# A change to a kernel

A Trainium2 kernel in raw Bass. Each change is traced through the code before it is run; then its result is given, and at the end why.

## The inputs

From the reference program:

~~~python
kernel_name = 'mk_decoder_preln_d2_seqx_r8_0bd736'
~~~

The reference program's inputs, by name, type and shape:

~~~text
x: float32 [16, 256, 128]
ctx_512: float32 [16, 64, 64]
L0_attn_in_proj_w: float32 [512, 128]
L0_attn_conv_w: float32 [256, 1, 4]
L0_attn_conv_b: float32 [256]
L0_attn_x_proj_w: float32 [40, 256]
L0_attn_dt_proj_w: float32 [256, 8]
L0_attn_dt_proj_b: float32 [256]
L0_attn_A_log: float32 [256, 16]
L0_attn_D: float32 [256]
L0_attn_out_proj_w: float32 [128, 256]
L0_attn_gate_w: float32 [8, 128]
L0_attn_w1: float32 [8, 512, 128]
L0_attn_w2: float32 [8, 128, 512]
L0_xattn_Wk: float32 [128, 128]
L0_xattn_bk: float32 [128]
L0_xattn_Wq: float32 [128, 128]
L0_xattn_bq: float32 [128]
L0_xattn_Wv: float32 [128, 128]
L0_xattn_bv: float32 [128]
L0_xattn_Wck: float32 [64, 128]
L0_xattn_bck: float32 [128]
L0_xattn_Wcq: float32 [128, 128]
L0_xattn_bcq: float32 [128]
L0_xattn_Wcv: float32 [64, 128]
L0_xattn_bcv: float32 [128]
L0_xattn_Wp: float32 [128, 128]
L0_xattn_bp: float32 [128]
L0_ffn_clip_x: float32 [1]
L0_ffn_clip_down: float32 [1]
L0_ffn_w_gate: float32 [352, 128]
L0_ffn_w_up: float32 [352, 128]
L0_ffn_w_down: float32 [128, 352]
L1_attn_w_in: float32 [128, 128]
L1_attn_w_out: float32 [128, 128]
L1_attn_w_gate: float32 [128, 128]
L1_attn_b_gate: float32 [128]
L1_attn_log_decay: float32 [64]
L1_attn_frequency: float32 [64]
L1_attn_coupling: float32 [4, 16, 16]
L1_attn_w_mlp1: float32 [512, 128]
L1_attn_b_mlp1: float32 [512]
L1_attn_w_mlp2: float32 [128, 512]
L1_attn_b_mlp2: float32 [128]
L1_attn_ln1_g: float32 [128]
L1_attn_ln1_b: float32 [128]
L1_attn_ln2_g: float32 [128]
L1_attn_ln2_b: float32 [128]
L1_xattn_ln1_g: float32 [128]
L1_xattn_ln1_b: float32 [128]
L1_xattn_ln2_g: float32 [128]
L1_xattn_ln2_b: float32 [128]
L1_xattn_a1_wq: float32 [16, 128, 32]
L1_xattn_a1_wk: float32 [16, 128, 32]
L1_xattn_a1_wv: float32 [16, 128, 32]
L1_xattn_a1_li1_w: float32 [512, 128]
L1_xattn_a1_li1_b: float32 [128]
L1_xattn_a1_lnx_g: float32 [128]
L1_xattn_a1_lnx_b: float32 [128]
L1_xattn_a1_lny_g: float32 [128]
L1_xattn_a1_lny_b: float32 [128]
L1_xattn_a1_ln3_g: float32 [128]
L1_xattn_a1_ln3_b: float32 [128]
L1_xattn_a1_li2_w: float32 [128, 512]
L1_xattn_a1_li2_b: float32 [512]
L1_xattn_a1_li3_w: float32 [512, 128]
L1_xattn_a1_li3_b: float32 [128]
L1_xattn_a2_wq: float32 [16, 128, 32]
L1_xattn_a2_wk: float32 [16, 64, 32]
L1_xattn_a2_wv: float32 [16, 64, 32]
L1_xattn_a2_li1_w: float32 [512, 128]
L1_xattn_a2_li1_b: float32 [128]
L1_xattn_a2_lnx_g: float32 [128]
L1_xattn_a2_lnx_b: float32 [128]
L1_xattn_a2_lny_g: float32 [64]
L1_xattn_a2_lny_b: float32 [64]
L1_xattn_a2_ln3_g: float32 [128]
L1_xattn_a2_ln3_b: float32 [128]
L1_xattn_a2_li2_w: float32 [128, 512]
L1_xattn_a2_li2_b: float32 [512]
L1_xattn_a2_li3_w: float32 [512, 128]
L1_xattn_a2_li3_b: float32 [128]
L1_ffn_Wr: float32 [8, 128]
L1_ffn_W1: float32 [8, 512, 128]
L1_ffn_W2: float32 [8, 128, 256]
~~~

## The kernel

This version passes the check below. Parts that the changes do not touch are left out, as marked.

~~~python
import itertools
import math
from contextlib import ExitStack
import concourse.bass as bass
from concourse import mybir
F32 = mybir.dt.float32
BF16 = mybir.dt.bfloat16
I32 = mybir.dt.int32
U32 = mybir.dt.uint32
ACT = mybir.ActivationFunctionType
ALU = mybir.AluOpType
AX_X = mybir.AxisListType.X
P = 128
NB, L = 16, 256
NT = NB * L // P
TB = L // P
C = 128
EPS = 1e-5
HOLES, BLANKS = 17, 16
def wait(eng, sem, value):
    if isinstance(value, int) and value <= 0:
        return
    eng.wait_ge(sem, value)
def turns(eng, n, first=1, last=0):
    for t in range(min(first, n)):
        yield t
# ... lines 27 to 31 left out
class Steps:
    def __init__(self, eng, sem):
        self.eng, self.sem = eng, sem
        self.base, self.n = 0, 0
        self.turn, self.per_turn, self.origin, self.peeled = None, None, None, 0
    def begin(self, turn):
        if isinstance(turn, int):
            if self.origin is None:
                self.base += self.n
            else:
                assert self.n == self.per_turn or self.n == 0, (self.n, self.per_turn)
                self.base = self.origin + turn * self.per_turn if not isinstance(self.turn, int) else self.base + self.n
            self.peeled = turn + 1
        else:
            if self.origin is None:
                self.per_turn = self.n
                self.base += self.n
                self.origin = self.base - self.peeled * self.per_turn
            assert self.n == self.per_turn, (self.n, self.per_turn)
            self.base = self.origin + turn * self.per_turn
        self.turn, self.n = turn, 0
    def done(self, ins):
        self.n += 1
        ins.then_inc(self.sem, 1)
    def sync(self):
        self.eng.wait_ge(self.sem, self.base + self.n)
    def do(self, ins):
        self.done(ins)
        self.sync()
    def hold(self, cell):
        self.sync()
        self.done(self.eng.tensor_tensor(cell[:, 1:2], cell[:, 0:1], cell[:, 0:1], ALU.add))
class Scope:
# ... lines 65 to 71 left out
    def sb(self, name, shape, dt=F32):
        return self.ctx.enter_context(self.nc.sbuf_tensor(self.prefix + name, shape, dt))
    def ps(self, name, shape, dt=F32):
        return self.ctx.enter_context(self.nc.psum_tensor(self.prefix + name, shape, dt))
    def sem(self, name):
        self.sems.append(self.nc.alloc_semaphore(name=self.prefix + name))
        return self.sems[-1]
def load_all(sp, sem, pairs):
    for dst, src in pairs:
        sp.dma_start(dst, src).then_inc(sem, 16)
    return 16 * len(pairs)
class Norm:
    def __init__(self, sc, tag, tiles):
# ... lines 85 to 90 left out
        self.var_ready = sc.sem(tag + "var_ready")
        self.rstd_ready = sc.sem(tag + "rstd_ready")
        self.power_ready = sc.sem(tag + "power_ready")
# ... lines 94 to 103 left out
    def stats(self, nc, ve, st, turn, src):
# ... lines 105 to 107 left out
        for t in range(self.tiles):
            st.done(nc.vector.bn_stats(self.stat[:, t, 0:6], src(t)))
        st.hold(self.cell)
        for t in range(self.tiles):
            st.done(nc.vector.bn_aggr(self.stat[:, t, 6:8], self.stat[:, t, 0:6]))
        st.sync()
        nc.vector.tensor_scalar(self.var[:], self.stat[:, :, 7:8], EPS, None, ALU.add).then_inc(self.var_ready, 1)
    def scaled(self, nc, ve, st, turn, src, dst):
        ve.wait_ge(self.rstd_ready, turn + 1)
        for t in range(self.tiles):
            st.done(nc.vector.tensor_scalar(dst(t), src(t), self.stat[:, t, 6:7], self.rstd[:, t, 0:1],
                                            ALU.subtract, ALU.mult))
def identity(nc, eng, ident, sem):
    eng.memset(ident, 0.0).then_inc(sem, 1)
    eng.wait_ge(sem, 1)
    eng.affine_select(out=ident, in_=ident, compare_op=ALU.not_equal, fill=1.0, base=0,
                      pattern=[[-1, ident.shape[-1]]], channel_multiplier=1).then_inc(sem, 1)
def layout1(i, np):
    w1 = i["L0_attn_w1"].reshape(8, 4, P, C)
    inp, xp = i["L0_attn_in_proj_w"], i["L0_attn_x_proj_w"]
    return {
# ... lines 129 to 135 left out
        "s1_xp_dt": xp[0:8].T.reshape(2, P, 8).transpose(1, 0, 2),
        "s1_dt": i["L0_attn_dt_proj_w"].T,
        "s1_dtb": i["L0_attn_dt_proj_b"].reshape(2, P).T,
        "s1_alog": i["L0_attn_A_log"].reshape(2, P, 16).transpose(1, 0, 2),
# ... lines 140 to 145 stand in the diff
    TAPS = 4
    with ExitStack() as ctx:
        sc = Scope(nc, ctx, "s1_")
        win = sc.sb("win", [P, 512])
# ... lines 150 to 198 left out
        names = ("weights", "zeroed", "selected", "setup", "step", "h_ready", "xn_ready", "ss_ready", "rr_ready", "turned",
# ... lines 200 to 203 left out
        S = {n: sc.sem(n) for n in names}
        block = ctx.enter_context(nc.Block())
        def rows(buf, t):
            return buf[:, TB * t:TB * t + TB, :] if isinstance(t, int) else buf[:, bass.ds(t * TB, TB), :]
        def row(buf, t, g):
# ... lines 209 to 217 left out
        LOADED = 16 * 13
        @block.sync
        def _(sp):
            pairs = [(conv[:, k, :], dram["s1_conv"][k:k + 1, :].to_broadcast([P, 256])) for k in range(TAPS)]
            pairs += [(win[:], dram["s1_win"]), (convb[:], dram["s1_convb"]), (xp_bc[:], dram["s1_xp_bc"]),
# ... lines 223 to 228 stand in the diff
            pool.memset(xnT[:, 0:TAPS - 1], 0.0).then_inc(S["zeroed"], 1)
            for c in range(2):
                pool.memset(decay[c][:, :, 0:1], 0.0).then_inc(S["zeroed"], 1)
            pool.wait_ge(S["zeroed"], 4)
            for q in range(3):
                pool.affine_select(out=sel[32 * q:32 * q + 32], in_=sel[32 * q:32 * q + 32],
                                   compare_op=ALU.not_equal, fill=1.0, base=0, pattern=[[-1, 32], [0, P]],
                                   channel_multiplier=1).then_inc(S["selected"], 1)
# ... lines 237 to 248 left out
            def size(t):
                pool.wait_ge(S["ss_ready"], t + 1)
                wait(pool, S["xn_ready"], t)
                st.done(nc.gpsimd.tensor_tensor(rr[:], ss[:], norm.power[:, :, 0], ALU.pow))
                st.hold(spare)
                nc.gpsimd.tensor_scalar(rr[:], rr[:], 1e12, math.sqrt(C), ALU.min, ALU.mult).then_inc(S["rr_ready"], 1)
            def split(t, s):
# ... lines 256 to 258 left out
                st.done(nc.gpsimd.tensor_tensor(bcr[:], bc[:], bc3[s][0:32, :], ALU.subtract))
                st.hold(spare)
                st.done(nc.gpsimd.tensor_copy(bc3[s][32:64, :], bcr[:]))
# ... lines 262 to 273 left out
            def root_out(t):
                pool.wait_ge(S["oss_ready"], t + 1)
                wait(pool, S["x2_ready"], t)
                st.done(nc.gpsimd.tensor_tensor(orr[:], oss[:], norm.power[:, :, 0], ALU.pow))
# ... lines 278 to 294 left out
        def _(ac):
            ac.wait_ge(S["weights"], LOADED)
            nc.scalar.activation(aneg[:], alog[:], ACT.Exp).then_inc(S["setup"], 1)
            def norm_in(t):
                ac.wait_ge(S["shifts"], t + 1)
                wait(ac, S["grown"], t)
                for g in range(TB):
                    ins = nc.scalar.activation(h[:, g, :], row2(xres, t, g), ACT.Identity, bias=shift[:, g:g + 1],
# ... lines 303 to 327 left out
            def front(t, s, done):
# ... lines 329 to 336 left out
                if done is not None:
                    size_out(done)
# ... lines 339 to 393 left out
        def _(pe):
            pe.wait_ge(S["weights"], LOADED)
# ... lines 396 to 486 left out
        def _(ve):
# ... lines 488 to 494 left out
            def stats(t):
# ... lines 496 to 499 left out
                for g in range(TB):
                    st.done(nc.vector.bn_stats(norm.stat[:, g, 0:6], row(xres, t, g)))
                st.hold(norm.cell)
                for g in range(TB):
                    st.done(nc.vector.bn_aggr(norm.stat[:, g, 6:8], norm.stat[:, g, 0:6]))
# ... lines 505 to 507 left out
            def grow(t):
                ve.wait_ge(S["h_ready"], t + 1)
                nc.vector.tensor_tensor(rows(xres, t), rows(xres, t), h[:], ALU.add).then_inc(S["grown"], 1)
# ... lines 511 to 517 left out
            def inputs(t, g):
# ... lines 519 to 523 left out
                for c in range(2):
                    ins = nc.vector.tensor_tensor(state[:, c, GN * g:GN * g + GN, :], bcP[g % 2][:],
                                                  du[:, c:c + 1, :].to_broadcast([P, GN, L]), ALU.mult)
                    if c == 0:
                        st.done(ins)
# ... lines 529 to 537 left out
            def outputs(t, g):
# ... lines 539 to 541 left out
                for c in range(2):
                    part = state[:, c, GN * g:GN * g + GN, :]
                    ins = nc.vector.tensor_tensor(part, part, bcP[g % 2][:], ALU.mult)
                    if c == 0:
                        st.done(ins)
                ins.then_inc(S["bc_used"], 1)
            def gate(t, s):
# ... lines 549 to 551 left out
                for c in range(2):
                    st.done(nc.vector.scalar_tensor_tensor(out=yT[:, c, :], in0=u[s][:, c, :], scalar=dskip[:, c:c + 1],
# ... lines 554 to 581 left out
def stage1(nc, xres, ident, dram):
    with ExitStack() as ctx:
        x2 = Scope(nc, ctx, "").sb("x2", [P, NT, C])
        mamba(nc, xres, x2, ident, dram)
        sparse(nc, xres, ident, dram, "m1_", False, dram["m1_store"], src=x2)
def mlp(nc, xres, ident, dram, tag, src, dst):
    G = 4
    N = NT // G
    W = G * P
    H = 4
    with ExitStack() as ctx:
        sc = Scope(nc, ctx, tag)
# ... lines 594 to 608 left out
        S = {n: sc.sem(n) for n in names}
        block = ctx.enter_context(nc.Block())
        def row(buf, t, g):
# ... lines 612 to 616 left out
        def _(sp):
            load_all(sp, S["loaded"], [(w1[:], dram[tag + "w1"]), (b1[:], dram[tag + "b1"]), (w2[:], dram[tag + "w2"]),
                                       (b2[:], dram[tag + "b2"]), (ln[:], dram[tag + "ln"])])
        @block.gpsimd
        def _(pool):
            pool.memset(ones[:], 1.0).then_inc(S["ones_ready"], 1)
            norm.setup(pool)
            for t in turns(pool, N):
                norm.root(nc, pool, t)
# ... lines 626 to 628 left out
        def _(ac):
            def turn_in(t):
                ac.wait_ge(S["turned"], t + 1)
                wait(ac, S["hidden"], t * H)
                nc.scalar.activation(xT[:], turnP[:], ACT.Identity, scale=ln[:, 0:1], bias=ln[:, 1:2]
                                     ).then_inc(S["xT_ready"], 1)
            ac.wait_ge(S["loaded"], 80)
            turn_in(0)
            for t in turns(ac, N, last=1):
                for c in range(H):
                    ac.wait_ge(S["hidden"], t * H + c + 1)
                    if c == 0:
                        wait(ac, S["out"], t)
                    nc.scalar.activation(act[:, c, :], hidP[c][:], ACT.Gelu, bias=b1[:, c:c + 1]).then_inc(S["acted"], 1)
                if not last(t):
                    turn_in(t + 1)
        @block.tensor
        def _(pe):
            pe.wait_ge(S["loaded"], 80)
            pe.wait_ge(S["ones_ready"], 1)
            def front(t):
                pe.wait_ge(S["xn_ready"], t + 1)
                wait(pe, S["xT_ready"], t)
                for g in range(G):
                    ins = nc.tensor.transpose(turnP[:, g * P:(g + 1) * P], xn[:, g, :], ident[:])
                ins.then_inc(S["turned"], 1)
            front(0)
            for t in turns(pe, N, last=1):
                pe.wait_ge(S["xT_ready"], t + 1)
                for c in range(H):
                    wait(pe, S["acted"], (t - 1) * H + c + 1)
                    nc.tensor.matmul(hidP[c][:], w1[:, c, :], xT[:], start=True, stop=True).then_inc(S["hidden"], 1)
                if not last(t):
                    front(t + 1)
                wait(pe, S["out_used"], t)
                pe.wait_ge(S["acted"], t * H + H)
                for g in range(G):
                    nc.tensor.matmul(outP[:, g, :], ones[:], b2[:], start=True, stop=False)
                    for c in range(H):
                        ins = nc.tensor.matmul(outP[:, g, :], act[:, c, g * P:g * P + P], w2[:, c, :], start=False, stop=(c == H - 1))
                ins.then_inc(S["out"], 1)
        @block.vector
        def _(ve):
            st = Steps(ve, S["step"])
            def front(t):
                st.done(nc.vector.tensor_tensor(rows(dst, t), rows(dst, t), rows(src, t), ALU.add))
                wait(ve, S["turned"], t)
                norm.rows(nc, ve, st, t, lambda g: row(src, t, g), lambda g: xn[:, g, :])
                st.sync()
                nc.vector.tensor_copy(seen[:], xn[:, 0, 0:1]).then_inc(S["xn_ready"], 1)
            front(0)
            for t in turns(ve, N, last=1):
                st.begin(t)
                if not last(t):
                    front(t + 1)
                ve.wait_ge(S["out"], t + 1)
                nc.vector.tensor_tensor(rows(dst, t), rows(dst, t), outP[:], ALU.add).then_inc(S["out_used"], 1)
class Prepare:
    def __init__(self, nc, sc, src, hat, dst, affine, twice, add_to):
# ... lines 688 to 691 left out
        self.hat_ready = sc.sem("hat_ready")
# ... lines 693 to 695 left out
    def row(self, buf, b, g):
# ... lines 697 to 703 left out
    def step(self, ve, st, b, k):
        nc, last = self.nc, k == self.norms
        if k > 0:
            read = self.src if k == 1 else self.dst
            write = self.hat if last else self.dst
            self.norm.scaled(nc, ve, st, b * self.norms + k - 1, lambda g: self.row(read, b, g), lambda g: self.row(write, b, g))
            if self.affine and k == self.norms - 1:
# ... lines 711 to 715 left out
                if self.add_to is not None:
                    st.done(nc.vector.tensor_tensor(self.rows(self.add_to, b), self.rows(self.add_to, b), mine, ALU.add))
        if not last:
            read = self.src if k == 0 else self.dst
            self.norm.stats(nc, ve, st, b * self.norms + k, lambda g: self.row(read, b, g))
# ... lines 721 to 723 left out
def attend_self(nc, ident, dram, tag, hat, base, dst, kind, D, ln, bias, src, affine=None, twice=False):
# ... lines 725 to 735 left out
    with ExitStack() as ctx:
        sc = Scope(nc, ctx, tag)
# ... lines 738 to 775 left out
        S = {n: sc.sem(n) for n in names}
        made = {n: sc.sem("made_" + n) for n in items}
        used = {n: sc.sem("used_" + n) for n in items}
        prep = Prepare(nc, sc, src, hat, base if affine else None, affine, twice, None)
        block = ctx.enter_context(nc.Block())
# ... lines 781 to 816 left out
        LOADED = 16 * len(loads)
        @block.sync
        def _(sp):
            load_all(sp, S["loaded"], loads)
        @block.gpsimd
        def _(pool):
            pool.memset(ones[:], 1.0).then_inc(S["ones_ready"], 1)
            if kind == "causal":
                pool.memset(mask16[:], 0.0).then_inc(S["masks"], 1)
                pool.wait_ge(S["masks"], 1)
                pool.affine_select(out=mask16[:], in_=mask16[:], compare_op=ALU.is_ge, fill=NEG, base=0,
                                   pattern=[[-1, P]], channel_multiplier=1).then_inc(S["masks"], 1)
            else:
# ... lines 830 to 832 left out
                pool.affine_select(out=two, in_=two, compare_op=ALU.is_gt, fill=0.0, base=0,
                                   pattern=[[0, 2], [-1, P]], channel_multiplier=1).then_inc(S["masks"], 1)
# ... lines 835 to 870 left out
        def _(ac):
            ac.wait_ge(S["loaded"], LOADED)
# ... lines 873 to 951 left out
        def _(pe):
            pe.wait_ge(S["loaded"], LOADED)
# ... lines 954 to 1074 left out
        def _(ve):
# ... lines 1076 to 1119 left out
            if affine:
                ve.wait_ge(S["loaded"], LOADED)
# ... lines 1122 to 1140 left out
def attend_cross(nc, ident, dram, tag, hat, base, dst, D, ln, bias, ctx_ln, affine=None, add_to=None):
# ... lines 1142 to 1148 left out
    NSEL = 4 if WIDE else 16
    HROWS = P // NSEL
    with ExitStack() as ctx:
        sc = Scope(nc, ctx, tag)
# ... lines 1153 to 1197 left out
        S = {n: sc.sem(n) for n in names}
        made = {n: sc.sem("made_" + n) for n in items}
        used = {n: sc.sem("used_" + n) for n in items}
        prep = Prepare(nc, sc, base, hat, base, affine, False, add_to) if affine else None
        block = ctx.enter_context(nc.Block())
# ... lines 1203 to 1232 left out
        LOADED = 16 * len(loads)
        @block.sync
        def _(sp):
            load_all(sp, S["loaded"], loads)
        @block.gpsimd
        def _(pool):
# ... lines 1239 to 1243 left out
            pool.affine_select(out=sel[:], in_=sel[:], compare_op=ALU.is_ge, fill=0.0, base=0,
                               pattern=[[-HROWS, NSEL]], channel_multiplier=1).then_inc(S["sel_ready"], 1)
            pool.wait_ge(S["sel_ready"], 2)
            pool.affine_select(out=sel[:], in_=sel[:], compare_op=ALU.is_ge, fill=0.0, base=HROWS - 1,
                               pattern=[[HROWS, NSEL]], channel_multiplier=-1).then_inc(S["sel_ready"], 1)
# ... lines 1249 to 1258 left out
            def stage_in(t, s):
                wait(pool, used["T"], t - 1)
                wait(pool, made["V"], t - 1)
# ... lines 1262 to 1315 left out
        def _(ac):
            ac.wait_ge(S["loaded"], LOADED)
# ... lines 1318 to 1396 left out
        def _(pe):
            pe.wait_ge(S["loaded"], LOADED)
# ... lines 1399 to 1461 left out
            def pv(t, s, u):
                i = u % 2
                pe.wait_ge(S["probT_ready"], t * U + u + 1)
                if u == 0:
                    pe.wait_ge(used["V"], t + 1)
# ... lines 1467 to 1494 left out
        def _(ve):
            st = Steps(ve, S["step"])
            st.begin(0)
            if ctx_ln:
                ve.wait_ge(S["loaded"], LOADED)
# ... lines 1500 to 1582 left out
def stage2(nc, xres, ident, dram):
    with ExitStack() as ctx:
        hat = Scope(nc, ctx, "").sb("hat2", [P, NT, C])
        attend_self(nc, ident, dram, "s2s_", hat, xres, xres, "causal", 8, False, True, xres)
        attend_cross(nc, ident, dram, "s2c_", hat, xres, xres, 8, False, True, False)
# ... lines 1588 to 1590 left out
def stage3(nc, xres, ident, dram):
    I = 352
    MC = [P, P, I - 2 * P]
    NC = len(MC)
    G = 4
    N = NT // G
# ... lines 1597 to 1599 left out
    with ExitStack() as ctx:
        sc = Scope(nc, ctx, "s3_")
# ... lines 1602 to 1636 left out
        names = ("loaded", "filled", "flat", "step", "w_q", "w_turned", "wT", "sig_ready", "xmax_ready", "xall_ready",
                 "xq_ready", "turned", "xqT_ready", "diag_ready", "wdrow_turned", "wdrow_ready", "gate", "up", "silu_ready",
                 "hid_ready", "hmax_ready", "hall_ready", "hq_ready", "out", "out_used", "id16", "y_ready")
        S = {n: sc.sem(n) for n in names}
        block = ctx.enter_context(nc.Block())
# ... lines 1642 to 1647 left out
        def row(buf, t, g):
# ... lines 1649 to 1655 left out
        def _(sp):
            sp.wait_ge(S["filled"], 2)
            cut = lambda w: w[0:2 * P, :].rearrange("(c p) h -> p c h", p=P)
            load_all(sp, S["loaded"],
                     [(wgu[:, 0, 0:2, :], cut(dram["s3_wg"])), (wgu[:, 1, 0:2, :], cut(dram["s3_wu"])),
                      (wgu[0:MC[2], 0, 2, :], dram["s3_wg"][2 * P:I, :]),
                      (wgu[0:MC[2], 1, 2, :], dram["s3_wu"][2 * P:I, :]),
                      (wd[:], dram["s3_wd"]), (clip[:], dram["s3_clip"].to_broadcast([P, 2]))])
        @block.gpsimd
        def _(pool):
            pool.memset(wgu[:, :, 2, :], 1.0).then_inc(S["filled"], 1)
            pool.memset(ones[:], 1.0).then_inc(S["filled"], 1)
            norm.setup(pool)
            for t in turns(pool, N):
                norm.root(nc, pool, t)
            pool.wait_ge(S["xmax_ready"], 1)
            nc.gpsimd.partition_all_reduce(xall[:], xmax[:], P, bass.bass_isa.ReduceOp.max).then_inc(S["xall_ready"], 1)
            pool.wait_ge(S["hmax_ready"], 1)
            nc.gpsimd.partition_all_reduce(hall[:], hmax[:], P, bass.bass_isa.ReduceOp.max).then_inc(S["hall_ready"], 1)
        @block.scalar
        def _(ac):
            nc.scalar.activation(ident16[:], ident[:], ACT.Copy).then_inc(S["id16"], 1)
            ac.wait_ge(S["loaded"], 16 * LOADS)
            nc.scalar.activation(sig[:], clip[:], ACT.Sigmoid).then_inc(S["sig_ready"], 1)
            ac.wait_ge(S["w_turned"], 1)
            nc.scalar.activation(wguT[:].rearrange("p a c f -> p (a c f)"), turnP[0][:, 0:2 * NC * P], ACT.Copy
                                 ).then_inc(S["wT"], 1)
            ac.wait_ge(S["w_turned"], 2)
            for c in range(NC):
                ins = nc.scalar.activation(wdT[0:MC[c], c, :], turnP[1][0:MC[c], c * P:(c + 1) * P], ACT.Copy)
            ins.then_inc(S["wT"], 1)
            ac.wait_ge(S["wdrow_turned"], 1)
            nc.scalar.activation(wdrow[:], upP[:, 0, 0:C], ACT.Copy).then_inc(S["wdrow_ready"], 1)
            for t, s in pairs(ac):
                ac.wait_ge(S["turned"], t + 1)
                nc.scalar.activation(cols(xqT[:], t), turnP[s][:, 0:W], ACT.Copy).then_inc(S["xqT_ready"], 1)
            for t in turns(ac, N):
                for c, m in enumerate(MC):
                    ac.wait_ge(S["gate"], t * NC + c + 1)
                    wait(ac, S["hid_ready"], (t - 1) * NC + c + 1)
                    nc.scalar.activation(silu[0:m, c, :], gateP[0:m, c, :], ACT.Silu, scale=guscale[0:m, c:c + 1]
                                         ).then_inc(S["silu_ready"], 1)
        @block.tensor
        def _(pe):
# ... lines 1700 to 1736 left out
        def _(ve):
# ... lines 1738 to 1741 left out
            ve.wait_ge(S["filled"], 2)
            st.done(nc.vector.tensor_reduce(wmax[:, 0:2 * NC], wgu[:].rearrange("p a c h -> p (a c) h"), AX_X, ALU.max,
# ... lines 1744 to 1747 left out
            for a in range(2):
                for c in range(NC):
                    st.done(nc.vector.tensor_scalar(wgu[:, a, c, :], wgu[:, a, c, :], winv[:, a * NC + c:a * NC + c + 1], QMAX,
                                                    ALU.mult, ALU.min))
            st.done(nc.vector.tensor_scalar(wd[:], wd[:], winv[:, 2 * NC:], QMAX, ALU.mult, ALU.min))
            st.sync()
            for b in (wgu, wd):
                st.done(nc.vector.tensor_scalar(b[:], b[:], -QMAX - 1.0, ROUND, ALU.max, ALU.add))
            st.sync()
            st.done(nc.vector.tensor_scalar(wguq[:], wgu[:], -ROUND, None, ALU.add))
# ... lines 1758 to 1760 left out
            for t in turns(ve, N):
                st.begin(t)
                norm.rows(nc, ve, st, t, lambda g: row(xres, t, g), lambda g: row(xn, t, g))
# ... lines 1764 to 1787 left out
            for c, m in enumerate(MC):
                st.done(nc.vector.tensor_reduce(hmaxs[0:m, c:c + 1], hid[0:m, c, :], AX_X, ALU.max, apply_absolute_value=True))
            st.done(nc.vector.memset(hmaxs[MC[2]:P, 2:3], 0.0))
# ... lines 1791 to 1797 left out
            for t, s in pairs(ve):
                rest.begin(t)
                for c, m in enumerate(MC):
                    rest.done(nc.vector.tensor_scalar(cols(hid[0:m, c, :], t), cols(hid[0:m, c, :], t), inv[0:m, 1:2], QMAX,
                                                      ALU.mult, ALU.min))
                rest.sync()
                for c, m in enumerate(MC):
                    rest.done(nc.vector.tensor_scalar(cols(hid[0:m, c, :], t), cols(hid[0:m, c, :], t), -QMAX - 1.0, ROUND,
# ... lines 1806 to 1815 left out
                rest.do(nc.vector.tensor_tensor(rows(xres, t), rows(xres, t), y[:].rearrange("p (g c) -> p g c", g=G), ALU.add))
# ... lines 1817 to 1823 left out
def stage4(nc, xres, ident, dram):
    K = 64
    G = 4
    N = NT // G
    W = G * P
    CH = W // K
# ... lines 1830 to 1837 left out
    with ExitStack() as ctx:
        sc = Scope(nc, ctx, "s4_")
# ... lines 1840 to 1888 left out
        S = {n: sc.sem(n) for n in names}
        scratch = nc.dram_tensor("s4_scratch", (3, K, 2 * K), F32, kind="Internal").ap()
        block = ctx.enter_context(nc.Block())
# ... lines 1892 to 1897 left out
        def row(buf, t, g):
# ... lines 1899 to 1902 left out
        def _(sp):
            load_all(sp, S["loaded"], [(win[:].rearrange("p a k -> p (a k)"), dram["s4_win"]), (wout[:], dram["s4_wout"]),
                                       (wg[:], dram["s4_wg"]), (bg[:], dram["s4_bg"]), (ld[:], dram["s4_ld"]),
                                       (fr[:], dram["s4_fr"]), (w1[:], dram["s4_w1"]), (b1[:], dram["s4_b1"]),
                                       (w2[:], dram["s4_w2"]), (b2[:], dram["s4_b2"]), (ln[:], dram["s4_ln"])])
            sp.wait_ge(S["zeroed"], 2)
            for i in range(4):
                sp.dma_start(cpl[16 * i:16 * i + 16, 16 * i:16 * i + 16], dram["s4_cpl"][i]).then_inc(S["blocks"], 16)
            sp.wait_ge(S["table_ready"], 1)
            sp.dma_start(scratch.rearrange("q k i -> k q i"), table[:]).then_inc(S["table_out"], 16)
            sp.wait_ge(S["table_out"], 16)
            for part_in in range(2):
                for part_out in range(2):
                    q = (0, 1)[part_out] if part_in == 0 else (2, 0)[part_out]
                    src = bass.AP(tensor=scratch.tensor, offset=q * K * 2 * K, ap=[[1, K], [2 * K, K], [1, K]])
                    sp.dma_start(mats[part_in * K:part_in * K + K, :, part_out, :], src).then_inc(S["mats_ready"], 16)
        @block.gpsimd
        def _(pool):
            pool.memset(cpl[:], 0.0).then_inc(S["zeroed"], 1)
            pool.memset(table[:], 0.0).then_inc(S["zeroed"], 1)
            pool.memset(ones[:], 1.0).then_inc(S["ones_ready"], 1)
            pool.iota(power[:], pattern=[[1, K]], base=0, channel_multiplier=0,
                      allow_small_or_imprecise_dtypes=True).then_inc(S["powers"], 1)
            pool.memset(hand[:], 0.0).then_inc(S["hand_ready"], 1)
            for a in range(2):
                pool.wait_ge(S["hand_ready"], a + 1)
                at = a * K + K - 1
                pool.affine_select(out=hand[:], in_=hand[:], compare_op=ALU.not_equal, fill=1.0, base=-257 * at,
                                   pattern=[[1, P]], channel_multiplier=256).then_inc(S["hand_ready"], 1)
            norm_a.setup(pool)
            norm_b.setup(pool)
            pool.wait_ge(S["powers"], 1)
            pool.wait_ge(S["mag_ready"], 1)
            nc.gpsimd.tensor_tensor(magp[:], magn[:].to_broadcast([K, K]), power[:], ALU.pow).then_inc(S["magp_ready"], 1)
            for t in turns(pool, N):
                norm_a.root(nc, pool, t)
                norm_b.root(nc, pool, t)
            def stage_in(t):
                wait(pool, S["cturned"], t)
                part = carr[:, t * CH:t * CH + CH, :] if isinstance(t, int) else carr[:, bass.ds(t * CH, CH), :]
                st.hold(cell)
                nc.gpsimd.tensor_copy(cs[:], part).then_inc(S["staged"], 1)
            st = Steps(pool, S["pool_step"])
            st.begin(0)
            st.done(nc.gpsimd.memset(cell[:], 0.0))
            pool.wait_ge(S["states_out"], 8)
            stage_in(0)
            norm_b.root(nc, pool, N)
            for t in turns(pool, N, last=1):
                st.begin(t)
                if not (isinstance(t, int) and t == N - 1):
                    stage_in(t + 1)
                    norm_b.root(nc, pool, t + 1 + N)
        @block.scalar
        def _(ac):
# ... lines 1958 to 1978 left out
            def back(t):
# ... lines 1980 to 1989 left out
            back(0)
            turn_in(0)
            for t in turns(ac, N, last=1):
# ... lines 1993 to 1997 left out
                if not (isinstance(t, int) and t == N - 1):
                    back(t + 1)
                    turn_in(t + 1)
        @block.tensor
        def _(pe):
# ... lines 2003 to 2081 left out
        def _(ve):
# ... lines 2083 to 2092 left out
            for part in (PI2, PI3):
                st.do(nc.vector.scalar_tensor_tensor(out=ang[:], in0=turn[:], scalar=-part, in1=ang[:], op0=ALU.mult, op1=ALU.add))
# ... lines 2095 to 2099 left out
            for q in range(2):
                st.done(nc.vector.tensor_tensor(table[:, q, K - 1:2 * K - 1], trig[:, q, :], magp[:], ALU.mult))
            st.sync()
            st.done(nc.vector.memset(table[:, 0, K - 1:K], 1.0))
            st.done(nc.vector.memset(table[:, 1, K - 1:K], 0.0))
            st.sync()
            nc.vector.tensor_scalar(table[:, 2, :], table[:, 1, :], -1.0, None, ALU.mult).then_inc(S["table_ready"], 1)
            for t, s in pairs(ve):
                st.begin(t)
                norm_a.rows(nc, ve, st, t, lambda g: row(xres, t, g), lambda g: row(x0, t, g))
                st.sync()
                wait(ve, S["turned"], t - 1)
                norm_b.rows(nc, ve, st, t, lambda g: row(x0, t, g), lambda g: xn[s][:, g, :])
# ... lines 2113 to 2116 left out
            def front(t, s):
# ... lines 2118 to 2121 left out
                rest.done(nc.vector.tensor_tensor(rows(xres, t), rows(xres, t), x1[:], ALU.add))
# ... lines 2123 to 2129 left out
            for t in turns(ve, N, last=1):
# ... lines 2131 to 2134 left out
                nc.vector.tensor_tensor(rows(xres, t), rows(xres, t), outP[:], ALU.add).then_inc(S["out_used"], 1)
# ... lines 2136 to 2159 left out
def sparse(nc, xres, ident, dram, tag, glu, store, src=None):
    G = 4
    N = NT // G
    E = 8
    HK = 2 if glu else 4
    D = C + 2
    BIG = 3.0e38
    CAP = NB * L
# ... lines 2168 to 2175 stand in the diff
        w1 = [sc.sb(f"w1{s}", [P, 4, P]) for s in range(B)]
        w2 = [sc.sb(f"w2{s}", [P, HK, C]) for s in range(B)]
        wr = sc.sb("wr", [P, E])
        norm = Norm(sc, "n_", G) if src is None else None
        row = sc.sb("row", [P, 2, NT, D])
        xnT = [sc.sb(f"xnT{s}", [P, G * P]) for s in range(2)]
        col = sc.sb("col", [P, NT, E])
        before = sc.sb("before", [P, P])
        ones = sc.sb("ones", [P, P])
        later = sc.sb("later", [P, E, NT])
        start = sc.sb("start", [P, E, NT])
        turn_w = sc.sb("turn_w", [P, E, CAP // W])
# ... lines 2188 to 2199 left out
        base = sc.sb("base", [P, E, NT])
# ... lines 2201 to 2203 left out
        full = sc.sb("full", [P, E, CAP // W])
# ... lines 2205 to 2211 left out
        map_own = sc.sb("map_own", [P, J], I32)
        xin = [sc.sb(f"xin{s}", [P, R, D]) for s in range(B)]
        xT = [sc.sb(f"xT{s}", [P, W]) for s in range(2)]
        silu = [sc.sb(f"silu{s}", [P, 2, W]) for s in range(2)]
# ... lines 2216 to 2222 stand in the diff
        yP = [sc.ps(f"yP{s}", [P, G * P]) for s in range(2)]
        names = ("weights", "consts", "step", "tail_step", "normed", "turned", "xnT_ready", "logits", "doubled", "apart", "exped",
                 "shares", "chosen", "ranked", "idx_ready", "map_ready", "sent", "xT_turned", "xT_ready", "hidden",
                 "gated", "acted", "summed", "scaled", "added")
# ... lines 2227 to 2233 stand in the diff
            return buf[:, i, :] if isinstance(i, int) else buf[:, bass.ds(i, 1), :]
        def group(buf, t):
            return buf[:, t * G:t * G + G, :] if isinstance(t, int) else buf[:, bass.ds(t * G, G), :]
        def tiles(eng):
            for q in turns(eng, J // B, first=2, last=1):
                for s in range(B):
                    yield q * B + s, s, q, (isinstance(q, int) and q == 0 and s == 0), (
                        isinstance(q, int) and q == J // B - 1 and s == B - 1)
# ... lines 2242 to 2244 left out
        def _(sp):
            load_all(sp, S["weights"], [(wr[:], dram[tag + "wr"])])
            sp.wait_ge(S["map_ready"], 1)
            sp.wait_ge(S["sent"], 16 * 2 * NT)
            for j, s, q, first, last in tiles(sp):
                wait(sp, S["scaled"], j - B + 1)
                r = sp.value_load(entry(map_row, j), min_val=0, max_val=E * CAP + E * W - W)
                e = sp.value_load(entry(map_own, j), min_val=0, max_val=E - 1)
                sp.dma_start(xin[s][:], xs[bass.ds(r, W), :].rearrange("(r p) c -> p r c", p=P)).then_inc(came[s], 16)
                sp.dma_start(w1[s][:], dram[tag + "w1"][:, bass.ds(e, 1), :, :].rearrange("p e k h -> p (e k) h")
                             ).then_inc(came[s], 16)
                sp.dma_start(w2[s][:], dram[tag + "w2"][:, bass.ds(e, 1), :, :].rearrange("p e k c -> p (e k) c")
                             ).then_inc(came[s], 16)
            for s in range(B):
# ... lines 2259 to 2267 stand in the diff
                      allow_small_or_imprecise_dtypes=True).then_inc(S["consts"], 1)
            pool.iota(start[:], pattern=[[CAP, E], [0, NT]], base=0, channel_multiplier=0,
                      allow_small_or_imprecise_dtypes=True).then_inc(S["consts"], 1)
            pool.iota(turn_w[:], pattern=[[0, E], [W, CAP // W]], base=0, channel_multiplier=0,
                      allow_small_or_imprecise_dtypes=True).then_inc(S["consts"], 1)
            pool.iota(tile_no[:], pattern=[[1, J], [0, E]], base=0, channel_multiplier=0,
                      allow_small_or_imprecise_dtypes=True).then_inc(S["consts"], 1)
            pool.iota(row[:, :, :, C], pattern=[[CAP, 2], [P, NT]], base=0, channel_multiplier=1,
                      allow_small_or_imprecise_dtypes=True).then_inc(S["consts"], 1)
            pool.memset(ones[:], 1.0).then_inc(S["consts"], 1)
            pool.memset(later[:], 1.0).then_inc(S["consts"], 1)
            pool.memset(before[:], 0.0).then_inc(S["consts"], 1)
            pool.wait_ge(S["consts"], 8)
            pool.memset(later[:, :, 0:1], 0.0).then_inc(S["consts"], 1)
            pool.affine_select(out=before[:], in_=before[:], compare_op=ALU.is_ge, fill=1.0, base=0,
                               pattern=[[-1, P]], channel_multiplier=1).then_inc(S["consts"], 1)
            if norm:
                norm.setup(pool)
                for t in turns(pool, N):
# ... lines 2287 to 2290 left out
            pool.wait_ge(filled, 32 * BLANKS)
            for t in range(NT):
                for k in range(2):
                    nc.gpsimd.indirect_dma_start(xs, bass.IndirectOffsetOnAxis(idx[:, k, t:t + 1], 0), row[:, k, t, :],
                                                 None).then_inc(S["sent"], 16)
            for j in range(J):
                s = j % B
                pool.wait_ge(S["scaled"], j + 1)
                for i in range(R):
                    nc.gpsimd.indirect_dma_start(acc, bass.IndirectOffsetOnAxis(to[s][:, i:i + 1], 0), y[s][:, i, :], None
                                                 ).then_inc(put[s], 16)
        @block.vector
        def _(ve):
            st = Steps(ve, S["step"])
            def front(t):
                if src is None:
                    norm.rows(nc, ve, st, t, lambda g: rows(xres, t, g), lambda g: rows(row[:, 0], t, g)[..., 0:C])
                else:
                    for g in range(G):
                        st.done(nc.vector.tensor_copy(rows(row[:, 0], t, g)[..., 0:C], rows(src, t, g)))
                st.sync()
                nc.vector.tensor_copy(count[:, 0:1], ends[:, 0:1]).then_inc(S["normed"], 1)
            def route():
                ve.wait_ge(S["logits"], N)
                ve.wait_ge(S["consts"], 10)
                wide = [P, NT, E]
                st.do(nc.vector.tensor_copy(lg[:], gateP[:, 0]))
                left = lg
                for k in range(2):
                    st.do(nc.vector.tensor_reduce(top[k][:], left[:], AX_X, ALU.max))
                    st.do(nc.vector.tensor_tensor(seek[:], left[:], top[k][:].to_broadcast(wide), ALU.is_lt))
                    st.do(nc.vector.scalar_tensor_tensor(out=seek[:], in0=seek[:], scalar=float(E), in1=col[:],
# ... lines 2323 to 2336 left out
                st.do(nc.vector.tensor_tensor(base[:], cum[:], tot[:], ALU.subtract))
                st.do(nc.vector.tensor_tensor(base[:], base[:], start[:], ALU.add))
                st.do(nc.vector.tensor_tensor(slot[:], gateP[:, 0], base[:].rearrange("p e t -> p t e"), ALU.add))
                for k in range(2):
# ... lines 2341 to 2343 left out
                    if k == 0:
                        st.done(ins)
# ... lines 2346 to 2349 left out
                nc.vector.tensor_copy(row[:, 0, :, C + 1], share[:, :, 0]).then_inc(S["shares"], 1)
                nc.vector.tensor_tensor(row[:, 1, :, C + 1], share[:, :, 0], ex[:, :, 0], ALU.mult
                                        ).then_inc(S["shares"], 1)
                st.do(nc.vector.tensor_tensor(full[:], cum[:, :, NT - 1:NT].to_broadcast([P, E, CAP // W]), turn_w[:], ALU.is_gt))
# ... lines 2354 to 2362 left out
                st.do(nc.vector.scalar_tensor_tensor(out=place[:], in0=owner[:], scalar=float(CAP), in1=place[:],
# ... lines 2364 to 2371 left out
            def gate(j, s):
                ve.wait_ge(S["gated"], j + 1)
                wait(ve, S["summed"], j - 1)
                halves = hidP[s % 2][:].rearrange("p (h c) n -> p h c n", c=2)
                nc.vector.tensor_tensor(act[s % 2][:], halves[:, :, 0, :], silu[s % 2][:], ALU.mult
                                        ).then_inc(S["acted"], 1)
            def scale(j, s, q):
                ve.wait_ge(S["summed"], j + 1)
                wait(ve, put[s], q * 16 * R)
                st.done(nc.vector.tensor_copy(to[s][:], xin[s][:, :, C]))
                for i in range(R):
                    ins = nc.vector.tensor_scalar(y[s][:, i, :], yP[s % 2][:, i * C:i * C + C],
                                                  xin[s][:, i, C + 1:C + 2], None, ALU.mult)
                    if i < R - 1:
                        st.do(ins)
                ins.then_inc(S["scaled"], 1)
            st.do(nc.vector.memset(ends[:], 0.0))
# ... lines 2389 to 2393 left out
            for j, s, q, first, last in tiles(ve):
# ... lines 2395 to 2398 left out
                if not last:
                    turn_in(j + 1, (s + 1) % B, q)
                if glu:
                    gate(j, s)
                if not first:
# ... lines 2404 to 2412 stand in the diff
        @block.scalar
        def _(ac):
            for j in turns(ac, N // 2):
                for s in range(2):
                    t = j * 2 + s
                    ac.wait_ge(S["turned"], t + 1)
                    wait(ac, S["logits"], t - 1)
                    nc.scalar.activation(xnT[s][:], turnP[s][:], ACT.Copy).then_inc(S["xnT_ready"], 1)
                    nc.scalar.activation(group(row[:, 1], t)[..., 0:C], group(row[:, 0], t)[..., 0:C], ACT.Copy
                                         ).then_inc(S["doubled"], 1)
            ac.wait_ge(S["apart"], 1)
            nc.scalar.activation(ex[:], ex[:], ACT.Exp).then_inc(S["exped"], 1)
            for j, s, q, first, last in tiles(ac):
                ac.wait_ge(S["hidden"], j + 1)
                if glu:
                    wait(ac, S["acted"], j - 1)
                    halves = hidP[s % 2][:].rearrange("p (h c) n -> p h c n", c=2)
                    nc.scalar.activation(silu[s % 2][:], halves[:, :, 1, :], ACT.Silu).then_inc(S["gated"], 1)
                else:
                    wait(ac, S["summed"], j - 1)
                    nc.scalar.activation(act[s % 2][:], hidP[s % 2][:], ACT.Gelu).then_inc(S["acted"], 1)
        @block.tensor
        def _(pe):
            pe.wait_ge(S["weights"], 16)
            for t in range(N):
# ... lines 2438 to 2440 left out
                for g in range(G):
                    ins = nc.tensor.transpose(turnP[s][:, g * P:(g + 1) * P], row[:, 0, t * G + g, 0:C], ident[:])
                ins.then_inc(S["turned"], 1)
                pe.wait_ge(S["xnT_ready"], t + 1)
                for g in range(G):
                    ins = nc.tensor.matmul(gateP[:, 0, t * G + g, :], xnT[s][:, g * P:(g + 1) * P], wr[:], start=True,
                                           stop=True)
                ins.then_inc(S["logits"], 1)
            pe.wait_ge(S["chosen"], 1)
            pe.wait_ge(S["consts"], 10)
            nc.tensor.matmul(gateP[:, 0], before[:], both[:], start=True, stop=True)
            nc.tensor.matmul(gateP[:, 1], ones[:], both[:], start=True, stop=True).then_inc(S["ranked"], 1)
            def turn(j, s, q):
                pe.wait_ge(came[s], 48 * q + 48)
                wait(pe, S["xT_ready"], j - 1)
                for i in range(R):
                    ins = nc.tensor.transpose(turnP[s % 2][:, i * P:i * P + P], xin[s][:, i, 0:C], ident[:])
# ... lines 2458 to 2464 left out
            def out(j, s):
                pe.wait_ge(S["acted"], j + 1)
                wait(pe, S["scaled"], j - 1)
                for i in range(R):
# ... lines 2469 to 2474 left out
            for j, s, q, first, last in tiles(pe):
                if not last:
                    turn(j + 1, (s + 1) % B, q if s < B - 1 else q + 1)
                hid(j, s)
                if not first:
                    out(j - 1, (s - 1) % B)
            out(J - 1, (J - 1) % B)
def stage5(nc, xres, ident, dram):
    with ExitStack() as ctx:
        sc = Scope(nc, ctx, "s5_")
# ... lines 2485 to 2487 left out
        attend_self(nc, ident, dram, "s5a_", hat, x, xo, "after", 32, True, False, xres,
                    affine=(dram["s5ln1_g"], dram["s5ln1_b"]), twice=True)
        mlp(nc, xres, ident, dram, "s5m_", xo, x)
        attend_cross(nc, ident, dram, "s5c_", hat, x, xo, 32, True, False, True,
                     affine=(dram["s5ln2_g"], dram["s5ln2_b"]), add_to=xres)
        mlp(nc, xres, ident, dram, "s5n_", xo, xres)
# ... lines 2494 to 2498 left out
def stage6(nc, xres, ident, dram):
    sparse(nc, xres, ident, dram, "m6_", True, dram["m6_store"])
# ... lines 2501 to 2511 left out
def build(nc, dram, out):
    with ExitStack() as ctx:
        sc = Scope(nc, ctx, "")
        xres = sc.sb("xres", [P, NT, C])
        ident = sc.sb("ident", [P, P])
        came = sc.sem("came")
        ready = sc.sem("ready")
        gone = sc.sem("gone")
        blank = sc.sb("blank", [P, HOLES, C + 2])
        blanked = sc.sem("blanked")
        filled = sc.sem("filled")
# ... lines 2523 to 2535 stand in the diff
                sp.wait_ge(came, 16)
            @block.gpsimd
            def _(pool):
                pool.memset(blank[:], 0.0).then_inc(blanked, 1)
                pool.wait_ge(blanked, 1)
                pool.iota(blank[:, :, C], pattern=[[1, HOLES]], base=2 * NB * L, channel_multiplier=HOLES,
                          allow_small_or_imprecise_dtypes=True).then_inc(blanked, 1)
                identity(nc, pool, ident[:], ready)
        for stage in STAGES:
            stage(nc, xres, ident, dram)
        with nc.Block() as block:
            @block.sync
            def _(sp):
                sp.dma_start(out.rearrange("(t p) c -> p t c", p=P), xres[:]).then_inc(gone, 16)
                sp.wait_ge(gone, 16)
def kernel(**inputs):
# ... lines 2552 to 2556 left out
    arrays, dram = {}, {}
    for name, a in laid.items():
        a = np.ascontiguousarray(a)
        arrays["in_" + name] = a
        dram[name] = nc.dram_tensor("in_" + name, a.shape, mybir.dt.from_np(a.dtype), kind="ExternalInput").ap()
    out = nc.dram_tensor("out", (NB * L, C), F32, kind="ExternalOutput").ap()
# ... lines 2563 to 2565 left out
~~~

## The check

Each version is built for the chip and then run in the instruction-level simulator with its race detector on. The run must end, and the outputs must be finite and agree with the reference within bounds. A version can fail by a data race, a semaphore race, a deadlock, NaN or inf, wrong values, a read of memory that it has not written, or a refusal by the build. The simulator fills memory that was never written with NaN and refuses most reads of bytes that still belong to an earlier tile.

## Change 1, to the kernel above

~~~diff
--- before.py
+++ after.py
@@ -140,6 +140,11 @@
         "s1_d": i["L0_attn_D"].reshape(2, P).T,
         "s1_out": i["L0_attn_out_proj_w"].T.reshape(2, P, C).transpose(1, 0, 2),
     }
+def fill_blanks(sp, xs, blank, blanked, filled):
+    sp.wait_ge(blanked, 2)
+    for k, b in itertools.product(range(2), range(BLANKS)):
+        part = xs[k][b * P * HOLES:(b + 1) * P * HOLES, :].rearrange("(p n) c -> p n c", p=P)
+        sp.dma_start(part, blank[:]).then_inc(filled, 16)
 def mamba(nc, xres, x2, ident, dram):
     NS, GN = 16, 4
     NG = NS // GN
@@ -223,6 +228,8 @@
                       (xp_dt[:], dram["s1_xp_dt"]), (dtw[:], dram["s1_dt"]), (dtb[:], dram["s1_dtb"]),
                       (alog[:], dram["s1_alog"]), (dskip[:], dram["s1_d"]), (wout[:], dram["s1_out"])]
             assert load_all(sp, S["weights"], pairs) == LOADED
+            sp.wait_ge(S["weights"], LOADED)
+            fill_blanks(sp, *dram["blank"])
         @block.gpsimd
         def _(pool):
             pool.memset(sel[:], 0.0).then_inc(S["zeroed"], 1)
@@ -2168,8 +2175,7 @@
     R = 2
     W = R * P
     J = CAP * 2 // W + E
-    B = 4
-    V = 2
+    B = 8
     xs, acc, filled = store
     with ExitStack() as ctx:
         sc = Scope(nc, ctx, tag)
@@ -2216,7 +2222,7 @@
         act = [sc.sb(f"act{s}", [P, HK, W]) for s in range(2)]
         to = [sc.sb(f"to{s}", [P, R], U32) for s in range(B)]
         y = [sc.sb(f"y{s}", [P, R, C]) for s in range(B)]
-        back = [sc.sb(f"back{s}", [P, 2, G, C]) for s in range(2)]
+        back = row[:, :, :, 0:C]
         turnP = [sc.ps(f"turnP{s}", [P, G * P]) for s in range(2)]
         hidP = [sc.ps(f"hidP{s}", [P, 4, W]) for s in range(2)]
         gateP = hidP[0][:, 0:2, :].rearrange("p k (t e) -> p k t e", e=E)
@@ -2227,7 +2233,7 @@
         S = {n: sc.sem(n) for n in names}
         came = [sc.sem(f"came{s}") for s in range(B)]
         put = [sc.sem(f"put{s}") for s in range(B)]
-        fetched = [sc.sem(f"fetched{s}") for s in range(2)]
+        fetched = [sc.sem(f"fetched{t}") for t in range(N)]
         block = ctx.enter_context(nc.Block())
         def rows(buf, t, g):
             i = t * G + g
@@ -2259,9 +2265,8 @@
                 sp.wait_ge(put[s], 16 * R * (J // B))
             halves = acc[0:2 * CAP, :].rearrange("(k n p) c -> p k n c", k=2, p=P)
             for t in range(N):
-                wait(sp, S["added"], t - 1)
                 for k in range(2):
-                    sp.dma_start(back[t % 2][:, k], halves[:, k, t * G:t * G + G, :]).then_inc(fetched[t % 2], 16)
+                    sp.dma_start(back[:, k, t * G:t * G + G], halves[:, k, t * G:t * G + G, :]).then_inc(fetched[t], 16)
         @block.gpsimd
         def _(pool):
             pool.iota(col[:], pattern=[[0, NT], [1, E]], base=0, channel_multiplier=0,
@@ -2404,9 +2409,9 @@
                     scale(j - 1, (s - 1) % B, q if s > 0 else q - 1)
             scale(J - 1, (J - 1) % B, (J - 1) // B)
             for t in range(N):
-                ve.wait_ge(fetched[t % 2], 32 * (t // 2 + 1))
+                ve.wait_ge(fetched[t], 32)
                 for k in range(2):
-                    ins = nc.vector.tensor_tensor(group(xres, t), group(xres, t), back[t % 2][:, k], ALU.add)
+                    ins = nc.vector.tensor_tensor(group(xres, t), group(xres, t), back[:, k, t * G:t * G + G], ALU.add)
                     if k == 0:
                         st.do(ins)
                 ins.then_inc(S["added"], 1)
@@ -2523,13 +2528,8 @@
         xs = [nc.dram_tensor(f"sorted{k}", (BLANKS * P * HOLES, C + 2), F32).ap() for k in range(2)]
         acc = nc.dram_tensor("parts", (2 * NB * L + P * HOLES, C), F32).ap()
         dram["m1_store"], dram["m6_store"] = (xs[0], acc, filled), (xs[1], acc, filled)
+        dram["blank"] = (xs, blank, blanked, filled)
         with nc.Block() as block:
-            @block.scalar
-            def _(ac):
-                ac.wait_ge(blanked, 2)
-                for k, b in itertools.product(range(2), range(BLANKS)):
-                    part = xs[k][b * P * HOLES:(b + 1) * P * HOLES, :].rearrange("(p n) c -> p n c", p=P)
-                    ac.dma_start(part, blank[:]).then_inc(filled, 16)
             @block.sync
             def _(sp):
                 sp.dma_start(xres[:], dram["x"].rearrange("(t p) c -> p t c", p=P)).then_inc(came, 16)
~~~

### Trace

1. The diff, hunk by hunk.
 - New `fill_blanks(sp, xs, blank, blanked, filled)`: 2 x 16 DMAs from `blank` into DRAM `xs[0]`, `xs[1]`; waits on `blanked`, increments `filled`.
 - `mamba`, SP block: a wait `weights >= LOADED`, then that call with `*dram["blank"]`.
 - `sparse`: `B` from 4 to 8, `V` removed. Touches `w1`, `w2`, `xin`, `to`, `y`, `came`, `put` and the turn count.
 - `back` becomes the view `row[:, :, :, 0:C]`; two SBUF buffers go.
 - `fetched`: N semaphores instead of 2.
 - SP tail: the wait on `added` goes; DMAs write `back[:, k, t*G:t*G+G]`, one semaphore per t.
 - Vector tail: waits `fetched[t] >= 32` and reads the new view.
 - `build`: `dram["blank"]` is added and the scalar block that filled the blanks is removed.

2. Moved fill. The tuple is `(xs, blank, blanked, filled)`, matching the parameters after `sp`. `blanked` reaches 2 from the memset and the iota in the first block's Pool program; the iota waits for 1, so 2 means both are complete. The SP wait in `mamba` is met. The destination `xs[k][b*2176:(b+1)*2176, :]` viewed as "p n c" is [128, 17, 130], and `blank` is [P, 17, 130]. The shapes agree and b = 15 ends at row 34816, the tensor's end.

3. Does every consumer of the fill still wait? The first write of `xs` by another agent is the Pool scatter in `sparse`, behind `pool.wait_ge(filled, 32 * BLANKS)`, which is 512. Increments: 32 DMAs x 16 = 512. Only the full total is waited for, so several DMAs in flight on one semaphore leave no ambiguity. SP reads `xs` after `sent >= 16*2*NT` = 1024, and the scatters were issued after `filled`. The `m6_` call uses `xs[1]` and the same 512. `stage1` calls `mamba` before `sparse`, so the fill is issued before its first waiter. `blank` and `filled` belong to `build`'s scope, so leaving mamba's scope does not release them, and no printed line writes `blank` again.

4. The added `sp.wait_ge(S["weights"], LOADED)` waits for 208 after `load_all` has issued 13 x 16 = 208. It closes without another engine's help.

5. `B = 8`: J = 4096*2/256 + 8 = 40, and J // B = 5 with no remainder. `turns(first=2, last=1)` gives q = 0 and 1 peeled, 2 and 3 in the middle, 4 last. The middle of `turns` is left out. Tiles: q=0 gives j 0..7, q=1 gives 8..15, q=4 gives 32..39; `last` is true at j = 39.

6. Slot reuse. SP at j=8, s=0 waits `scaled >= 1`: tile 0 is scaled, so `xin[0]` has had its vector reads. `scale` follows `summed`, hence the PE reads of `w2[0]`, and `w1[0]` was read earlier for the hidden product. At j=39 the wait is for 32, tile 31's scaling, which is slot 7's previous user. For `came[s]`: three DMAs give 48 per q, and PE waits `48*q+48`, with q+1 passed when s = 7. The next three on the same slot go out only after that slot's scale, so no later increment can fill an earlier count.

7. `put[s]`: `wait(ve, put[s], q*16*R)` is 32q. Tile j = 8q+s comes after q earlier users of the slot, each adding 2 x 16. For j=8, 32 covers tile 0's scatters of `y[0]` and `to[0]`. Pool uses `j % B`, the same s. The final SP wait is 16*2*5 = 160 = 5 x 32 per slot. The last scale call uses s = 7, q = (J-1)//B = 4, so 128. Correct. For s=0 the scale call takes q-1 and slot 7: at j=8 it scales tile 7 with q=0, no wait, as that slot's first user. Correct.

8. Could the two-deep buffers lose parity? They are picked by `s % 2`; 8q is even, so `s % 2 == j % 2`, and (s+1)%8 at s=7 gives 0 while j+1 is even. The waits `j - 1` keep their meaning.

9. Step counting in `Steps`: turn 0 lacks one `scale`, because `if not first` skips j=0. Turn 1 is full. At the first dynamic begin, `per_turn = self.n` is taken from turn 1, and `base = origin + 2*per_turn`. At q=4, `base = origin + 4*per_turn`. Turn 4's length does not affect an earlier base. The begin call itself is in the omitted lines 2395 to 2398.

10. Does 8-fold unrolling of `value_load` run out of registers? The traced tiles go from 4 turns x 4 = 16 to 4 x 8 = 32, so 64 loads instead of 32 per call, if the omitted middle of `turns` traces one body. Each pair is used immediately by three DMAs. The printed lines do not show the builder's register handling, and the Trainium skill does not state a limit; it remains an uncertainty.

11. Is `V` still used? No printed line reads `V`. Omitted lines cannot be judged.

12. Space for `m1_`, the larger call. Per added slot: `w1` 2048, `w2` 2048, `xin` 1040, `to` 8, `y` 1024 = 6168; four more is 24672, less 8192 for `back`: +16480 bytes. Outer buffers: `xres` 16384, `x2` 16384, `ident` 512, `blank` 8840 = 42120. Printed buffers in `sparse`: `w1`+`w2` 32768, `row` 33280, `xnT` 4096, `xin` 8320, `y` 8192, `act` 8192, `silu` 4096, `xT` 2048, small tables about 6400; about 107400. Together near 149500 against roughly 208 KiB (212992). The omitted ones are mostly 1 KiB routing tables (NT*E*4 = 1024), so about 60 KB of room should hold. PSUM is unchanged. Semaphores rise by 4+4+6 = 14; 25 names plus 24 indexed stays far from 256.

13. `back` over `row`. Shape of a slice: `row` is [P,2,32,130], so `back[:, k, 4t:4t+4]` is [P,4,128] with row step 130. `halves[:, k, ...]` is [P,4,128], `group(xres, t)` is [P,4,128]. Fp32 rows of 512 contiguous bytes at step 520 are element aligned. Both memories are SBUF/DRAM, legal for DMA, and the vector read is SBUF.

14. Who still uses columns 0:C of `row` when the DMA overwrites them? The scatters read `row[:, k, t, :]`; SP waited for `sent >= 1024` = 64 x 16, the full total, before its tile loop, so every read has landed. PE transposes of `row[:, 0]` precede `logits`, which `route` waits for (N) before the map, and SP waits `map_ready`. ScalarE reads half 0 and writes half 1 under `doubled`. Does anything order it against the new DMA? The scatter reads those bytes and needs that order already; its wait line is omitted. Given that order, `sent` carries it to SP. The tail does not use the normalised rows again: it adds `back` to `xres`. Columns C and C+1 are not in the view, and `scale` reads those from `xin`, not `row`.

15. Does removing `wait added` open a race? The eight t ranges 0..3, 4..7, ..., 28..31 and two k are disjoint, so no range is written twice. `fetched[t]` receives exactly 2 x 16 = 32 and its wait is 32, so t=0 and t=7 each mean both DMAs landed. `acc` is read after all `put` totals. In `m6_` the scatters into `acc` follow stage 1's vector waits on all eight fetches.

16. Forecast. Nothing printed yields a race, a bad count or a missing writer. The riskiest access is the fetch into `row[:, k, ..., 0:C]`, over bytes the scatters read; `sp.wait_ge(S["sent"], 16 * 2 * NT)` closes it. Residual risk is a build matter: an unseen use of `V`, registers, or unseen buffers. A pass is expected.

Verdict before the run: it passes the check (chance of passing: 85 in 100).

### Result

The version failed with a data race.

~~~text
RaceCondition: Single-core race (core 0)
WRITE(parts) without proper synchronization with prior op WRITE(parts) that updates m1_put5 to 48, but this WRITE only waited on m1_put5 >= 32 since its last clear or decrement (16 increments before that are not counted). Both are SDMA packets (numbered per (queue, engine) ring, over the whole run, in the order their producers registered them): prior is packet #90 on SWDGE queue 0 (qPoolDynamic) engine 11; current is packet #100 on SWDGE queue 0 (qPoolDynamic) engine 11: same ring (engine 11), but no packet from #90 up to (not including) #100 carries DMB or WB, and a bit on the later packet it [cut]
Prior Instruction I-3608 :  PL DMACopy out=[dt.float32@parts_set:[[128, 10368], [1, 128]]] in=[dt.float32@m1_y5_set:[[256, 128], [1, 128]], dt.uint32@m1_to5_set:[[2, 128], [1, 1]], R[Pool_last_index_3606]] queue=qPoolDynamic mode=Copy oob_is_err=True cce_op=AluOpType.bypass single_packet=False ant_dge_precooked=False  update:S[m1_put5]+=16
Current Instruction I-3643 :  PL DMACopy out=[dt.float32@parts_set:[[128, 10368], [1, 128]]] in=[dt.float32@m1_y2_set:[[256, 128], [1, 128]], dt.uint32@m1_to2_set:[[2, 128], [1, 1]], R[Pool_last_index_3641]] queue=qPoolDynamic mode=Copy oob_is_err=True cce_op=AluOpType.bypass single_packet=False ant_dge_precooked=False  update:S[m1_put2]+=16
~~~

## Trying a fix

put5 to 48 is tile 13's first scatter; ten packets later the put2 scatter is tile 18's. Both write parts. Blank rows at distance 2176 carry the same hole index, because fill_blanks repeats one blank; with expert starts 4096 apart, two experts' padded tiles can share holes. Pool waits only for scaled, and scale(j) waits for tile j - B. So B = 8 orders tile 18 after tile 10 (put2 at 32) and, through scale(13), put5 only to 32; B = 4 had covered tile 14, hence 13. One ring does not order two writes. The message is cut. The fault is the line B = 8. A repair must restore the four-tile distance; a Pool wait does so for both sparse calls and keeps eight slots.

~~~diff
--- before.py
+++ after.py
@@ -2301,4 +2301,5 @@
             for j in range(J):
                 s = j % B
+                wait(pool, put[(j - B // 2) % B], 16 * R * ((j - B // 2) // B + 1))
                 pool.wait_ge(S["scaled"], j + 1)
                 for i in range(R):
~~~

Before tile 18, Pool has waited at tile 17 for put5 at 64, so tile 13's writes have landed. Tiles 0 to 3 give a count of 0 and skip the wait. Later counts come only from scatters already issued, so no deadlock arises, and the slot's next increments follow the wait on Pool. No space is added. Tiles fewer than four apart remain as unordered as in the passing kernel. The hidden risk is the fetch into row. Chance of passing: 88 in 100.

The patched version passed the check.

The run confirms that ordering each scatter after those at least four tiles back clears the race. It cures the overlap met here, with `B = 8` kept; it was not run on a chip. "`put2` at 32" is false: `scale(18)` waits `q * 16 * R` = 64. Scatters in flight fall back to the old window. Tiles one to three apart can still share holes. Hole ids distinct across any eight consecutive tiles would mend this without the Pool wait, so the try's "must restore the four-tile distance" is too strict.

## Why change 1 failed

Writes to one `acc` row need a completion wait between them. The Trainium skill's "DMA: Bandwidth & Descriptors" says that a shared engine and queue does not order two DMAs. With four slots, the `put[s]` wait in `scale(17)` also protected `acc`, by holding tile 18's scatter behind tile 13's.

On a chip. By the code a chip would keep right outputs: the colliding rows lie at or above 8192, receive products with a zero share, and `acc[0:2 * CAP, :]` never reads them.

The trace in hindsight. Step 7 checked `put[s]` as protection of `y[s]` and `to[s]`, but never asked which rows of `acc` the scatters of different slots write. Step 2 had the evidence in hand: it matched [128, 17, 130] and followed the copies to row 34816 without reading the values in column C, which `base=2 * NB * L, channel_multiplier=HOLES` makes identical in every copy.

About 8192 / 8 = 1024 rows per expert puts an expert's last window near a = 3 or 4, counted from 0. That window shares hole ids with window a + 1 of the next expert, likely a + 2 tiles later, so a meeting at distance 5 was foreseeable: behind a wait before, without one after. Step 16's "Nothing printed yields a race" is therefore false. It named the fetch into `row` as the riskiest access, and the widened scatter window went unranked. Steps 5 and 6 recount correctly.

To carry over. When a buffer rotation in front of indirect scatters is deepened, check the destination rows of all scatters now in flight, padding ids included, since the slot semaphore orders only tiles B or more apart.
